# A change to a kernel

A Trainium2 kernel in Tile. Each change is traced through the code before it is run; then its result is given, and at the end why.

## The inputs

The reference program's inputs, by name, type and shape:

~~~text
x: float32 [8, 512, 2048]
ctx_4096: float32 [8, 512, 2048]
mask_Bx1x4096_ff1: float32 [8, 1, 2048]
g_xattn: float32 [1]
g_ffn: float32 [1]
L0_xattn_Wq: float32 [256, 512]
L0_xattn_bq: float32 [256]
L0_xattn_Wk: float32 [256, 512]
L0_xattn_bk: float32 [256]
L0_xattn_Wv: float32 [256, 512]
L0_xattn_bv: float32 [256]
L0_xattn_Wo: float32 [512, 256]
L0_xattn_bo: float32 [512]
L0_ffn_router_weight: float32 [64, 2048]
L0_ffn_router_bias: float32 [64]
L0_ffn_expert_bias: float32 [64, 2048]
~~~

## The kernel

This version passes the check below. Parts that the changes do not touch are left out, as marked.

~~~python
import math
from contextlib import ExitStack
import concourse.bass as bass
import concourse.tile as tile
from concourse import mybir
from concourse.masks import make_identity
from concourse._compat import with_exitstack
F32 = mybir.dt.float32
BF16 = mybir.dt.bfloat16
AF = mybir.ActivationFunctionType
ALU = mybir.AluOpType
AX = mybir.AxisListType
PSUM = bass.MemoryType.PSUM
P = 128
EPS = 1e-5
NEG = -1e9
def bf16_terms(value, n):
    import ml_dtypes
    terms = []
    for _ in range(n):
        t = float(ml_dtypes.bfloat16(value))
        terms.append(t)
# ... lines 23 to 46 left out
):
    nc = tc.nc
    B, D, S = x.shape
    DK = wqT.shape[1]
    E = eb.shape[0]
    H = 8
    DH = DK // H
    W = P
    NM = D // P
    NE = DK // P
    HR = P // DH
    CW = 512
    NCH = S // CW
    NPP = 2
    HW = NPP * W
    NH = CW // HW
    NK = S // P
    KC = CW // P
    NC = B * NCH
    NG = NC * NH
    SPB = NCH * NH
    SW = 512
    scale = 1.0 / math.sqrt(DH)
    const = ctx.enter_context(tc.tile_pool(name="const", bufs=1))
    work = ctx.enter_context(tc.tile_pool(name="work", bufs=2))
    small = ctx.enter_context(tc.tile_pool(name="small", bufs=2))
    ps_sc = ctx.enter_context(tc.tile_pool(name="ps_sc", bufs=1, space=PSUM))
    ps_tr = ctx.enter_context(tc.tile_pool(name="ps_tr", bufs=2, space=PSUM))
    ps_mm = ctx.enter_context(tc.tile_pool(name="ps_mm", bufs=2, space=PSUM))
    ctx.enter_context(tc.manual_schedule())
    def columns(ch):
        return slice((ch % NCH) * CW, (ch % NCH + 1) * CW)
    def rows_of(t, b, cs):
        return t[b, :, cs].rearrange("(m p) s -> p m s", p=P)
    raw, xn, cxs, mks, xr = {}, {}, {}, {}, {}
    def load_raw(b, i):
        m, j = i // (S // SW), i % (S // SW)
        t = work.tile([P, SW], F32, tag="raw", name=f"raw_{b}_{i}")
        nc.sync.dma_start(t, x[b, m * P : (m + 1) * P, j * SW : (j + 1) * SW])
        raw[b, i] = t
    def load_xn(ch):
        t = work.tile([P, NM, CW], F32, tag="xn", name=f"xn_{ch}")
        nc.sync.dma_start(t, rows_of(x, ch // NCH, columns(ch)))
        xn[ch] = t
    def load_cx(ch, h, queue=nc.sync):
        t = work.tile([P, NM, HW], F32, tag="cx", name=f"cx_{ch}_{h}")
        s0 = (ch % NCH) * CW + h * HW
        queue.dma_start(t, rows_of(c, ch // NCH, slice(s0, s0 + HW)))
        cxs[ch, h] = t
    def load_mask(ch):
        t = work.tile([P, CW], F32, tag="mk", name=f"mk_{ch}", bufs=4)
        nc.sync.dma_start(t, masks[ch // NCH, :, columns(ch)].to_broadcast([P, CW]))
        mks[ch] = t
    def load_xr(ch, queue=nc.sync):
        t = work.tile([P, NM, CW], F32, tag="xr", name=f"xr_{ch}", bufs=6)
        queue.dma_start(t, rows_of(x, ch // NCH, columns(ch)))
        xr[ch] = t
    wv_sb = const.tile([P, NM, DK], F32, name="wv_sb")
    wq_sb = const.tile([P, NM, DK], F32, name="wq_sb")
    wk_sb = const.tile([P, NM, DK], F32, name="wk_sb")
    wo_sb = const.tile([P, NE, D], F32, name="wo_sb")
    rw_sb = const.tile([P, NK, E], F32, name="rw_sb")
    eb_sb = const.tile([2 * E, S], F32, name="eb_sb")
    bv_sb = const.tile([P, DK], F32, name="bv_sb")
    rb_sb = const.tile([P, E], F32, name="rb_sb")
    bq_sb = const.tile([P, NE], F32, name="bq_sb")
    bk_sb = const.tile([P, NE], F32, name="bk_sb")
    bo_sb = const.tile([P, NM], F32, name="bo_sb")
    gates = const.tile([P, 2], F32, name="gates")
    for j in range(NCH):
        xr[j] = work.tile([P, NM, CW], F32, tag="xr", name=f"xr_{j}", bufs=6)
# ... lines 118 to 145 left out
    ident = const.tile([P, P], F32, name="ident")
    make_identity(nc, ident)
    ident2 = const.tile([P, E], F32, name="ident2")
    for i in range(2):
        nc.vector.tensor_copy(
            ident2[i * E : (i + 1) * E, :], ident[i * E : (i + 1) * E, i * E : (i + 1) * E]
        )
    ones = const.tile([P, P], F32, name="ones")
    nc.vector.memset(ones, 1.0)
    negw = const.tile([P, P], BF16, name="negw")
    nc.vector.memset(negw, 0.0)
    terms = bf16_terms(NEG, 3)
# ... lines 158 to 160 left out
    d1, d2 = slice(0, NM // 2), slice(NM // 2, NM)
    ws = [const.tile([P, NM // 2, DK], F32, name=f"ws{i}") for i in (1, 2, 4)]
# ... lines 163 to 171 left out
    half = const.tile([P, NM], F32, name="half")
    nc.vector.memset(half, -0.5)
    tgates = const.tile([P, 2], F32, name="tgates")
    rwsum = const.tile([P, E], F32, name="rwsum")
    spare = const.tile([P, 1], F32, name="spare")
    def table_of_exps():
        nc.scalar.activation(spare, half[:, 0:1], AF.Exp)
    st1, ln1, st2, lns, nmrs = {}, {}, {}, {}, {}
    def aggregate(st, n, name, m0=0, m1=NM):
        if name not in lns:
            lns[name] = (
                small.tile([P, NM, 2], F32, tag="mv", name=f"mv{name}", bufs=4),
                small.tile([P, NM], F32, tag="var", name=f"v{name}"),
                small.tile([P, NM], F32, tag="rstd", name=f"rs{name}", bufs=4),
                small.tile([P, NM], F32, tag="newton", name=f"y{name}"),
                small.tile([P, NM], F32, tag="nmean", name=f"nmean{name}", bufs=4),
            )
        mv, v, r = lns[name][:3]
        ms = slice(m0, m1)
        for m in range(m0, m1):
            nc.vector.bn_aggr(mv[:, m, :], st[:, m, :n, :])
        nc.vector.tensor_scalar(v[:, ms], mv[:, ms, 1], EPS, None, ALU.add)
        nc.gpsimd.tensor_tensor(r[:, ms], v[:, ms], half[:, ms], ALU.pow)
    def refine(name, m0=0, m1=NM):
        mv, v, r, y, nmean = lns[name]
        ms = slice(m0, m1)
        nc.vector.tensor_tensor(y[:, ms], r[:, ms], r[:, ms], ALU.mult)
        nc.vector.tensor_tensor(y[:, ms], y[:, ms], v[:, ms], ALU.mult)
        nc.vector.tensor_scalar(y[:, ms], y[:, ms], -0.5, 1.5, ALU.mult, ALU.add)
        nc.vector.tensor_tensor(r[:, ms], r[:, ms], y[:, ms], ALU.mult)
        nc.vector.tensor_scalar(nmean[:, ms], mv[:, ms, 0], -1.0, None, ALU.mult)
        if m1 == NM:
            del lns[name]
        return nmean, r
    def statistics(b, m, piece, x_):
        if b not in st1:
            st1[b] = small.tile([P, NM, S // 512, 6], F32, tag="st1", name=f"st1_{b}")
        nc.vector.bn_stats(st1[b][:, m, piece, :], x_)
    def stats_x(b, i):
        per = S // SW
        m, j = i // per, i % per
        t = raw.pop((b, i))
        for k in range(SW // 512):
            statistics(b, m, j * (SW // 512) + k, t[:, k * 512 : (k + 1) * 512])
    def norm(ch, ms=range(NM), engines=None):
        nmean, rs = ln1[ch // NCH]
        if ch // NCH not in nmrs and not engines:
            nmr = small.tile([P, NM], F32, tag="nmr", name=f"nmr_{ch}")
            nc.vector.tensor_tensor(nmr, nmean, rs, ALU.mult)
            nmrs[ch // NCH] = nmr
        source = xr[ch] if ch < NCH else xn[ch]
        if ch not in xn:
            xn[ch] = work.tile([P, NM, CW], F32, tag="xn", name=f"xn_{ch}")
        for m in ms:
            e = engines[m % 2] if engines else nc.scalar
            if e is nc.scalar:
                e.activation(
                    xn[ch][:, m, :], source[:, m, :], AF.Identity,
                    bias=nmrs[ch // NCH][:, m : m + 1], scale=rs[:, m : m + 1],
                )
                continue
            e.tensor_scalar(
                xn[ch][:, m, :], source[:, m, :], nmean[:, m : m + 1], rs[:, m : m + 1],
                ALU.add, ALU.mult,
            )
    xts = {}
    c1, c2 = slice(0, CW // 2), slice(CW // 2, CW)
    def sums_of_x(ch, k):
        b11, b12 = xn[ch][:, d1, c1], xn[ch][:, d1, c2]
        b21, b22 = xn[ch][:, d2, c1], xn[ch][:, d2, c2]
        if k == 0:
            xts[ch] = work.tile([P, 3, NM // 2, CW // 2], F32, tag="xt", name=f"xt_{ch}", bufs=1)
        t2, t3, t4 = (xts[ch][:, i, :, :] for i in range(3))
        if k == 0:
            nc.gpsimd.tensor_tensor(t3, b22, b12, ALU.subtract)
        elif k == 1:
            nc.gpsimd.tensor_tensor(t2, t3, b11, ALU.add)
        else:
            nc.gpsimd.tensor_tensor(b12, b12, b11, ALU.subtract)
            nc.gpsimd.tensor_tensor(t4, t2, b21, ALU.subtract)
    qss, kss, vTs, m01s, mnegs = {}, {}, {}, {}, {}
    def mask(ch):
        m01 = work.tile([P, CW], F32, tag="m01", name=f"m01_{ch}", bufs=1)
        nc.vector.tensor_scalar(m01, mks[ch], 0.0, scale, ALU.is_gt, ALU.mult)
        mneg = work.tile([P, CW], BF16, tag="mneg", name=f"mneg_{ch}")
        nc.vector.tensor_scalar(mneg, m01, 0.0, None, ALU.is_equal)
        m01s[ch], mnegs[ch] = m01, mneg
        qss[ch] = work.tile([P, NE, CW], F32, tag="qs", name=f"qs_{ch}")
        kss[ch] = work.tile([P, NE, CW], F32, tag="ks", name=f"ks_{ch}")
    late = []
    def product(shape, name, r=None):
        if late:
            late.append(late.pop(0))
            r = late[0]
        if r is not None:
            return ps_sc.tile(shape, F32, tag=f"sc{r}", name=name)
        return ps_mm.tile(shape, F32, tag="mm", name=name)
    def first_queries_and_keys():
        parts = [(w, e, product([P, CW], f"pf_{i}_{e}", NE * i + e))
                 for i, w in enumerate((wq_sb, wk_sb)) for e in range(NE)]
        for m0 in range(0, NM, 2):
            for i, (w, e, pt) in enumerate(parts):
                for m in (m0, m0 + 1):
                    nc.tensor.matmul(
                        pt, w[:, m, e * P : (e + 1) * P], xn[0][:, m, :],
                        start=(m == 0), stop=(m == NM - 1),
                    )
                if m0 == 0:
                    continue
                if i < NE:
                    nc.scalar.activation(
                        qss[0][:, e, :], pt, AF.Identity, bias=bq_sb[:, e : e + 1]
                    )
                else:
                    nc.vector.scalar_tensor_tensor(
                        kss[0][:, e, :], pt, bk_sb[:, e : e + 1], m01s[0], ALU.add, ALU.mult
                    )
            yield
    def queries_and_keys(ch, e, between):
        es = slice(e * P, (e + 1) * P)
        x_, t_ = xn[ch], xts[ch]
        q, k = qss[ch][:, e, :], kss[ch][:, e, :]
        bq_, bk_, m01 = bq_sb[:, e : e + 1], bk_sb[:, e : e + 1], m01s[ch]
        s1, s5, u2, u4 = (
            work.tile([P, CW // 2], F32, tag=t, name=f"{t}_{ch}_{e}", bufs=1)
            for t in ("s1", "s5", "u2", "u4")
        )
        banks = [product([P, 2, CW // 2], f"qk_{ch}_{e}_0")]
        def block(i, w_, xb):
            out_ = banks[i // 2][:, i % 2, :]
            for j in range(NM // 2):
                nc.tensor.matmul(
                    out_, w_[:, j, es], xb[:, j, :], start=(j == 0), stop=(j == NM // 2 - 1)
                )
            return out_
        p1 = block(0, w11, x_[:, d1, c1])
        p6 = block(1, ws2, t_[:, 0, :, :])
# ... lines 309 to 311 left out
        p2 = block(2, w12, x_[:, d2, c1])
        p5 = block(3, ws1, x_[:, d1, c2])
# ... lines 314 to 318 left out
        p7 = block(4, w21, t_[:, 1, :, :])
        p3 = block(5, ws4, x_[:, d2, c2])
        u3 = work.tile([P, CW // 2], F32, tag="s1", name=f"u3_{ch}_{e}", bufs=1)
        nc.vector.scalar_tensor_tensor(u3, p7, bq_, u2, ALU.add, ALU.add)
        nc.gpsimd.tensor_tensor(q[:, c2], u3, s5, ALU.add)
        nc.vector.scalar_tensor_tensor(k[:, c2], p3, bk_, u4, ALU.add, ALU.add)
        between(1)
        banks.append(product([P, 2, CW // 2], f"qk_{ch}_{e}_3"))
        p4 = block(6, w22, t_[:, 2, :, :])
        nc.vector.tensor_tensor(q[:, c1], p4, u3, ALU.add)
        nc.vector.tensor_tensor(k, k, m01, ALU.mult)
    pvs = {}
    def values(ch, h, i, r=None):
        if (ch, h) not in pvs:
            pvs[ch, h] = product([P, NPP, DK], f"pv_{ch}_{h}", r)
        cx, pv = cxs[ch, h], pvs[ch, h]
        for m in range(NM):
            nc.tensor.matmul(
                pv[:, i, :], cx[:, m, i * W : (i + 1) * W], wv_sb[:, m, :],
                start=(m == 0), stop=(m == NM - 1),
            )
    def values_out(ch, h):
        pv = pvs.pop((ch, h))
        del cxs[ch, h]
        vT = work.tile([P, NPP, DK], F32, tag="vT", name=f"vT_{ch}_{h}", bufs=4)
        nc.vector.tensor_tensor(vT, pv, bv_sb[:, None, :].to_broadcast([P, NPP, DK]), ALU.add)
        vTs[ch, h] = vT
    pairs = {}
    def scores(g):
        ch, h = g // NH, g % NH
        sc = [ps_sc.tile([P, NPP, NE, W], F32, tag=f"sc{r}", name=f"sc_{g}_{r}") for r in range(HR)]
        rows = [slice(r * DH, (r + 1) * DH) for r in range(HR)]
        bias = mnegs[ch][:, h * HW : (h + 1) * HW].rearrange("p (a w) -> p a w", w=W)
        for r in range(HR):
            nc.tensor.matmul(
                sc[r], negw[rows[r], :],
                bias[rows[r], :, None, :].to_broadcast([DH, NPP, NE, W]),
                start=True, stop=False,
            )
        for i in range(NPP):
            ws = slice(h * HW + i * W, h * HW + (i + 1) * W)
            for e in range(NE):
                for r in range(HR):
                    nc.tensor.matmul(
                        sc[r][:, i, e, :], qss[ch][rows[r], e, ws], kss[ch][rows[r], e, ws],
                        start=False, stop=(i == NPP - 1 and e == NE - 1),
                    )
        nmx = small.tile([P, HR, NPP, NE], F32, tag="nmx", name=f"nmx_{g}")
        at = [work.tile([P, H, W], F32, tag="at", name=f"at_{g}_{i}", bufs=4) for i in range(NPP)]
        rsum = small.tile([P, NPP, H], F32, tag="rsum", name=f"rsum_{g}")
        pairs[g] = {"sc": sc, "nmx": nmx, "at": at, "rsum": rsum, "atT": {}}
    def maxima(g, rs):
        p = pairs[g]
        for r in rs:
            nc.vector.tensor_reduce(p["nmx"][:, r, :, :], p["sc"][r], AX.X, ALU.max, negate=True)
    def exps(g, q):
        p = pairs[g]
        i = q // 2
        for r in (2 * (q % 2), 2 * (q % 2) + 1):
            for e in range(NE):
                h = e * HR + r
                nc.scalar.activation(
                    p["at"][i][:, h, :], p["sc"][r][:, i, e, :], AF.Exp,
                    bias=p["nmx"][:, r, i, e : e + 1], accum_out=p["rsum"][:, i, h : h + 1],
                )
    def divide(g, i, engine=None):
        p = pairs[g]
        rs = p["rsum"][:, i, :]
        nc.vector.reciprocal(rs, rs)
        (engine or nc.gpsimd).tensor_tensor(
            p["at"][i], p["at"][i], rs[:, :, None].to_broadcast([P, H, W]), ALU.mult
        )
    os_ = {}
    def turn(g, k):
        p = pairs[g]
        i, e = k // NE, k % NE
        if e == 0:
            p["atT"][i] = work.tile([P, H, W], F32, tag="atT", name=f"atT_{g}_{i}")
        pt = ps_tr.tile([P, HR, W], F32, tag="tr", name=f"pt_{g}_{k}")
        for r in range(HR):
            nc.tensor.transpose(pt[:, r, :], p["at"][i][:, e * HR + r, :], ident)
        p["pt"] = pt
    def turned(g, k):
        p = pairs[g]
        i, e = k // NE, k % NE
        nc.scalar.copy(p["atT"][i][:, e * HR : (e + 1) * HR, :], p.pop("pt"))
    def weigh(g):
        p = pairs[g]
        ch, hf = g // NH, g % NH
        if late:
            pa = product([P, NE, NPP, W], f"pa_{g}")
        else:
            pa = ps_tr.tile([P, NE, NPP, W], F32, tag="tr", name=f"pa_{g}")
        for i in range(NPP):
            for h in range(H):
                e, r = h // HR, h % HR
                nc.tensor.matmul(
                    pa[r * DH : (r + 1) * DH, e, i, :], vTs[ch, hf][:, i, h * DH : (h + 1) * DH],
                    p["atT"][i][:, h, :], start=True, stop=True,
                )
        p["pa"] = pa
    def weighed(g):
        ch, hf = g // NH, g % NH
        if hf == 0:
            os_[ch] = work.tile([P, NE, CW], F32, tag="o", name=f"o_{ch}")
        nc.scalar.copy(
            os_[ch][:, :, hf * HW : (hf + 1) * HW],
            pairs[g]["pa"].rearrange("p e i w -> p e (i w)"),
        )
        del pairs[g], vTs[ch, hf]
    x1T, lgT, pos, pls = {}, {}, {}, {}
    whole = slice(0, CW)
    halves = [slice(i * HW, (i + 1) * HW) for i in range(NH)]
    def gelu(ch, cs=whole):
        o = os_[ch][:, :, cs]
        nc.scalar.activation(o, o, AF.Gelu)
    def attend(ch, m, cs=whole, r=None):
        po = product([P, CW], f"po_{ch}_{m}_{cs.start}", r)
        for e in range(NE):
            nc.tensor.matmul(
                po[:, cs], wo_sb[:, e, m * P : (m + 1) * P], os_[ch][:, e, cs],
                start=(e == 0), stop=(e == NE - 1),
            )
        xc = xr[ch][:, m, cs]
        t = work.tile([P, CW], F32, tag="x1T", name=f"t_{ch}_{m}_{cs.start}", bufs=4)
        nc.vector.scalar_tensor_tensor(
            t[:, cs], po[:, cs], bo_sb[:, m : m + 1], mks[ch][:, cs], ALU.add, ALU.mult
        )
        nc.gpsimd.tensor_tensor(xc, t[:, cs], xc, ALU.add)
    st2n = {}
    def statistics2(ch, m, cs=whole):
        b = ch // NCH
        if b not in st2:
            st2[b] = small.tile([P, NM, NCH + 1, 6], F32, tag="st2", name=f"st2_{b}")
        n = st2n.get((b, m), 0)
        st2n[b, m] = n + 1
        nc.vector.bn_stats(st2[b][:, m, n, :], xr[ch][:, m, cs])
    def turn_x(ch, k):
        px = ps_tr.tile([P, NM, P], F32, tag="tr", name=f"px_{ch}_{k}")
        for m in range(NM):
            nc.tensor.transpose(px[:, m, :], xr[ch][:, m, k * P : (k + 1) * P], ident)
        t = work.tile([P, NM, P], F32, tag="x1T", name=f"x1T_{ch}_{k}", bufs=4)
        nc.scalar.copy(t, px)
        x1T[ch, k] = t
    def logits(ch):
        pl = product([P, D], f"pl_{ch}")
        for k in range(KC):
            rows = slice((k % 2) * E, (k % 2 + 1) * E)
            nc.tensor.matmul(
                pl[rows, :], rw_sb[:, (ch % NCH) * KC + k, :],
                x1T.pop((ch, k)).rearrange("p m d -> p (m d)"),
                start=(k < 2), stop=(k >= KC - 2),
            )
        pls[ch] = pl
    def logits_out(ch):
        b = ch // NCH
        pl = pls.pop(ch)
        if ch % NCH == 0:
            lgT[b] = work.tile([P, D], F32, tag="lgT", name=f"lgT_{b}", bufs=1)
            nc.vector.tensor_copy(lgT[b], pl)
        else:
            nc.vector.tensor_tensor(lgT[b], pl, lgT[b], ALU.add)
    experts = {}
    def gather(b):
        pg = ps_tr.tile([P, NM, E], F32, tag="tr", name=f"pg_{b}")
# ... lines 484 to 488 left out
        lg = small.tile([P, NM, E], F32, tag="lg", name=f"lg_{b}", bufs=1)
        nc.scalar.copy(lg, pg)
        experts[b]["lg"] = lg
    def choose(b):
        t = experts[b]
        lg, rs, nmean = t["lg"], t["rs"], t["nmean"]
        for m in range(NM):
            nc.vector.scalar_tensor_tensor(
                lg[:, m, :], rwsum, nmean[:, m : m + 1], lg[:, m, :], ALU.mult, ALU.add
            )
        for m in range(NM):
            nc.vector.scalar_tensor_tensor(
                lg[:, m, :], lg[:, m, :], rs[:, m : m + 1], rb_sb, ALU.mult, ALU.add
            )
        nm = small.tile([P, NM], F32, tag="nm", name=f"nm_{b}")
        nc.vector.tensor_reduce(nm, lg, AX.X, ALU.max, negate=True)
        es = small.tile([P, NM], F32, tag="es", name=f"es_{b}")
        t.update(es=es, nm=nm)
    def choose_exps(b):
        t = experts[b]
        lg, es, nm = t["lg"], t["es"], t["nm"]
        for m in range(NM):
            nc.scalar.activation(
                lg[:, m, :], lg[:, m, :], AF.Exp, bias=nm[:, m : m + 1],
                accum_out=es[:, m : m + 1],
            )
    def select(b):
        t = experts[b]
        lg, es = t["lg"], t["es"]
        nc.vector.reciprocal(es, es)
        nc.vector.tensor_tensor(lg, lg, es[:, :, None].to_broadcast([P, NM, E]), ALU.mult)
        top = small.tile([P, NM, 8], F32, tag="top", name=f"top_{b}")
        rest = small.tile([P, NM, E], F32, tag="rest", name=f"rest_{b}", bufs=1)
        for m in range(NM):
            nc.vector.max(top[:, m, :], lg[:, m, :])
        for m in range(NM):
            nc.vector.match_replace(rest[:, m, :], top[:, m, :], lg[:, m, :], 0.0)
        nc.vector.tensor_tensor(rest, lg, rest, ALU.subtract)
        a = small.tile([P, NM], F32, tag="xa", name=f"xa_{b}")
        d = small.tile([P, NM], F32, tag="xd", name=f"xd_{b}")
        nc.vector.tensor_reduce(a, top, AX.X, ALU.add)
        nc.vector.tensor_tensor(a, a, t["rs"], ALU.mult)
        nc.vector.tensor_scalar_mul(a, a, tgates[:, 1:2])
        nc.vector.tensor_tensor(d, a, t["nmean"], ALU.mult)
        nc.vector.tensor_scalar(a, a, 1.0, None, ALU.add)
        t.update(a=a, d=d, rest=rest)
    def turn_weights(b):
        t = experts[b]
        rest = t.pop("rest")
        wT = small.tile([P, NM // 2, P], F32, tag="wT", name=f"wT_{b}", bufs=1)
        pw = product([P, NM // 2, P], f"pw_{b}", None if late else 1)
        for mp in range(NM // 2):
            nc.tensor.transpose(
                pw[:, mp, :], rest[:, 2 * mp : 2 * mp + 2, :].rearrange("p m e -> p (m e)"), ident
            )
        nc.scalar.copy(wT, pw)
        t["wT"] = wT
    def scale_x(b, k, on_act=False):
        t = experts[b]
        j, mp = k // 2, k % 2
        for m in (2 * mp, 2 * mp + 1):
            xc = xr[b * NCH + j][:, m, :]
            a, d = t["a"][:, m : m + 1], t["d"][:, m : m + 1]
            if on_act:
                nc.scalar.activation(xc, xc, AF.Identity, bias=d, scale=a)
            else:
                nc.gpsimd.tensor_scalar(xc, xc, a, d, ALU.mult, ALU.add)
    def mix(b, k):
        t = experts[b]
        j, mp = k // 2, k % 2
        ch, js = b * NCH + j, slice(j * CW, (j + 1) * CW)
        pb = []
        for i in range(2):
            rows = slice(i * E, (i + 1) * E)
            pt = product([P, CW], f"pb_{b}_{k}_{i}")
            nc.tensor.matmul(pt, t["wT"][rows, mp, :], eb_sb[rows, js], start=True, stop=True)
            pb.append(pt)
        for i in range(2):
            xc = xr[ch][:, 2 * mp + i, :]
            nc.vector.tensor_tensor(xc, pb[i], xc, ALU.add)
        nc.sync.dma_start(
            rows_of(out, b, columns(ch))[:, 2 * mp : 2 * mp + 2, :],
            xr[ch][:, 2 * mp : 2 * mp + 2, :],
        )
        if mp == 1:
            del xr[ch]
    def first_statistics(m0):
        for m in (m0, m0 + 1):
# ... lines 577 to 588 left out
    pvs[1, 0] = ps_tr.tile([P, NPP, DK], F32, tag="tr", name="pv_1_0")
# ... lines 590 to 611 left out
    nc.vector.tensor_scalar_mul(bo_sb, bo_sb, tgates[:, 0:1])
    load_mask(1)
    NPIECE = NM * S // SW
    queue = [(b, i) for b in range(1, B) for i in range(NPIECE)]
    for i in range(2):
        load_raw(*queue.pop(0))
    def router_sums():
        pr = ps_tr.tile([P, E], F32, tag="tr", name="pr")
        for k in range(NK):
            nc.tensor.matmul(pr, ones, rw_sb[:, k, :], start=(k == 0), stop=(k == NK - 1))
        nc.scalar.copy(rwsum, pr)
    LAG = 12
    PER = NPIECE // SPB
    last = NC - 1
    pieces_left = [(b, i) for b in range(1, B) for i in range(NPIECE)]
    for g in range(NG - NH):
        ch, h = g // NH, g % NH
        even = h == 0
        nxt = ch + 1
        g1 = g - 1 if g >= 1 else None
        g2 = g - 2 if g >= 2 else None
        n_pieces = [4, 4, 4, 2, 2][g] if g < 5 else PER
        pieces = [pieces_left.pop(0) for _ in range(n_pieces) if pieces_left]
        mb, mk = (g - LAG) // SPB, (g - LAG) % SPB
        steps = [mk] if mb >= 0 else []
        xch = ch - 2 if even and ch >= 2 else None
        lch = ch - 2 if not even and ch >= 2 else None
        pch = ch - 1 if not even and ch >= 1 else None
        vals = [] if (nxt, h) == (1, 0) or nxt == last else [(nxt, h)]
        b4 = ch // NCH - 1
        fin = g % SPB if b4 >= 0 else None
        def turn_(k):
            if g1 is not None:
                turn(g1, k)
                turned(g1, k)
        def turn_x_(k):
            if xch is not None:
                turn_x(xch, k)
        if even:
            if nxt > 1:
                load_cx(nxt, 1)
            if nxt < last and nxt + 1 >= NCH:
                load_xn(nxt + 1)
        elif nxt < last:
            load_cx(nxt + 1, 0)
        if even and NCH <= ch - 1:
            load_xr(ch - 1)
        scores(g)
        if g2 is not None:
            weigh(g2)
            weighed(g2)
        maxima(g, (0, 1))
        maxima(g, (2, 3))
        def read_x(n):
            for b, i in pieces[:n]:
                stats_x(b, i)
                if queue:
                    load_raw(*queue.pop(0))
            del pieces[:n]
        if len(pieces) > PER:
            read_x(len(pieces) - PER)
        exps(g, 0)
        if even:
            if xch is not None:
                for m in (2, 3):
                    attend(xch, m)
                del os_[xch], mks[xch]
            exps(g, 1)
            exps(g, 2)
            mask(nxt)
            turn_(0)
            turn_(1)
            exps(g, 3)
            if fin != 4:
                for k in steps:
                    scale_x(mb, k)
            divide(g, 0)
            if g == 0:
                load_mask(2)
        else:
            exps(g, 1)
            if lch is not None:
                logits(lch)
                logits_out(lch)
            turn_(0)
            exps(g, 2)
            exps(g, 3)
            if fin == 5 and b4 + 2 < B:
                aggregate(st1.pop(b4 + 2), S // 512, f"1_{b4 + 2}")
            if g == 5:
                aggregate(st1.pop(1), S // 512, "1_1")
            for k in steps:
                scale_x(mb, k)
            divide(g, 0)
        def between(i):
            if even:
                turn_x_(i)
            elif i == 0:
                turn_(1)
                if fin == 3:
                    gather(b4)
                if pch is not None:
                    gelu(pch)
            else:
                turn_(2)
                if pch is not None and nxt < last:
                    load_mask(nxt + 1)
        queries_and_keys(nxt, h, between)
        if fin == 5 and b4 + 2 < B:
            ln1[b4 + 2] = refine(f"1_{b4 + 2}")
        if g == 5:
            ln1[1] = refine("1_1")
        if fin == 3:
            choose(b4)
        divide(g, 1)
        if not even and nxt < last:
            if (nxt + 1) % NCH == 0:
                norm(nxt + 1)
            sums_of_x(nxt + 1, 0)
        if fin == 4:
            select(b4)
        def stats():
            if even and xch is not None:
                for m in range(NM):
                    statistics2(xch, m)
            read_x(len(pieces))
        if fin != 4:
            stats()
        if fin == 2:
            aggregate(st2.pop(b4), NCH, f"2_{b4}")
        if even:
            turn_x_(2)
            for c_, h_ in vals:
                values(c_, h_, 0, 0)
                turn_(2)
                values(c_, h_, 1)
            if not vals:
                turn_(2)
            if nxt < last and (nxt + 1) % NCH:
                norm(nxt + 1, (0, 1))
            for c_, h_ in vals:
                values_out(c_, h_)
            if fin == 4:
                stats()
            turn_x_(3)
            if fin == 4:
                turn_weights(b4)
            turn_(3)
            if nxt < last and (nxt + 1) % NCH:
                norm(nxt + 1, (2, 3))
            if fin == 4:
                for k in steps:
                    scale_x(mb, k)
            if fin == 2:
                nmean, rs = refine(f"2_{b4}")
                experts[b4] = {"nmean": nmean, "rs": rs}
        else:
            turn_(3)
            if pch is not None:
                table_of_exps()
            if fin == 3:
                choose_exps(b4)
            for c_, h_ in vals:
                values(c_, h_, 0, 0)
                values(c_, h_, 1)
                values_out(c_, h_)
            if pch is not None:
                for m in (0, 1):
                    attend(pch, m, r=m + 1)
            if nxt < last:
                sums_of_x(nxt + 1, 1)
                sums_of_x(nxt + 1, 2)
        if g == 1:
            router_sums()
            nc.gpsimd.tensor_scalar_mul(wo_sb, wo_sb, tgates[:, 0:1])
        if g == 3:
            nc.gpsimd.tensor_scalar_mul(eb_sb, eb_sb, tgates[:, 1:2])
        for k in steps:
            mix(mb, k)
    z, b, h0 = last, B - 1, NG - NH
    load_xr(z - 1)
    scores(h0)
    weigh(h0 - 2)
    weighed(h0 - 2)
    maxima(h0, (0, 1))
    maxima(h0, (2, 3))
    exps(h0, 0)
    for m in (2, 3):
        attend(z - 2, m)
    for k in (2, 3):
        scale_x(b - 1, k)
    exps(h0, 1)
    divide(h0, 0)
    turn(h0 - 1, 0)
    turned(h0 - 1, 0)
    values(z, 0, 0)
    turn(h0 - 1, 1)
    turned(h0 - 1, 1)
    values(z, 0, 1)
    values_out(z, 0)
    exps(h0, 2)
    exps(h0, 3)
    divide(h0, 1)
    turn_x(z - 2, 0)
    values(z, 1, 0)
    turn_x(z - 2, 1)
    values(z, 1, 1)
    values_out(z, 1)
    for m in range(NM):
        statistics2(z - 2, m)
    turn(h0 - 1, 2)
    turned(h0 - 1, 2)
    turn_x(z - 2, 2)
    mix(b - 1, 2)
    turn(h0 - 1, 3)
    turned(h0 - 1, 3)
    turn_x(z - 2, 3)
    mix(b - 1, 3)
    load_xr(z)
    g = h0 + 1
    scores(g)
    weigh(g - 2)
    weighed(g - 2)
    maxima(g, (0, 1))
    maxima(g, (2, 3))
    logits(z - 2)
    logits_out(z - 2)
    exps(g, 0)
    for k in (0, 1):
        turn(g - 1, k)
        turned(g - 1, k)
    exps(g, 1)
    divide(g, 0)
    for k in (2, 3):
        turn(g - 1, k)
        turned(g - 1, k)
    exps(g, 2)
    for k in (4, 5, 6, 7):
        scale_x(b - 1, k)
    mix(b - 1, 4)
    weigh(g - 1)
    weighed(g - 1)
    exps(g, 3)
    divide(g, 1)
    for k in (0, 1):
        turn(g, k)
        turned(g, k)
    gelu(z - 1)
    mix(b - 1, 5)
    for k in (2, 3):
        turn(g, k)
        turned(g, k)
    late += [0, 1, 2, 3, None, None]
    weigh(g)
    weighed(g)
    gelu(z)
    mix(b - 1, 6)
    for m in range(NM):
        attend(z - 1, m)
    mix(b - 1, 7)
    for k in range(KC):
        attend(z, k)
        turn_x(z - 1, k)
    table_of_exps()
    logits(z - 1)
    logits_out(z - 1)
    for m in range(NM):
        statistics2(z - 1, m)
        statistics2(z, m)
    for k in range(KC):
        turn_x(z, k)
    aggregate(st2.pop(b), NCH, f"2_{b}")
    logits(z)
    logits_out(z)
    nmean, rs = refine(f"2_{b}")
    experts[b] = {"nmean": nmean, "rs": rs}
    gather(b)
    choose(b)
    choose_exps(b)
    select(b)
    turn_weights(b)
    for k in range(2 * NCH):
        scale_x(b, k, k % 2 == 0)
    for k in range(2 * NCH):
        mix(b, k)
_TRANSPOSED = ["L0_xattn_Wq", "L0_xattn_Wk", "L0_xattn_Wv", "L0_xattn_Wo", "L0_ffn_router_weight"]
_INS = [
    "x", "ctx_4096", "mask_Bx1x4096_ff1", "g_xattn", "g_ffn",
# ... lines 900 to 903 left out
_OUT = ((8, 512, 2048), "float32")
def kernel(**inputs):
# ... lines 906 to 910 left out
    for name in _INS:
# ... lines 912 to 914 left out
        args.append(
            nc.dram_tensor(f"in_{name}", a.shape, mybir.dt.from_np(a.dtype), kind="ExternalInput").ap()
        )
    shape, dtype = _OUT
    res = nc.dram_tensor(
# ... lines 920 to 926 left out
~~~

## The check

Each version is built for the chip and then run in the instruction-level simulator with its race detector on. The run must end, and the outputs must be finite and agree with the reference within bounds. A version can fail by a data race, a semaphore race, a deadlock, NaN or inf, wrong values, a read of memory that it has not written, or a refusal by the build. The simulator fills memory that was never written with NaN and refuses most reads of bytes that still belong to an earlier tile. Tile gives a tile its slot at its first write; tiles of one tag take their slots in the order in which the code first writes them, while other ready work may be reordered; a deadlock over slots is found when the kernel is built.

## Change 1, to the kernel above

~~~diff
--- before.py
+++ after.py
@@ -94,7 +94,7 @@
         queue.dma_start(t, rows_of(c, ch // NCH, slice(s0, s0 + HW)))
         cxs[ch, h] = t
     def load_mask(ch):
-        t = work.tile([P, CW], F32, tag="mk", name=f"mk_{ch}", bufs=4)
+        t = work.tile([P, CW], F32, tag="mk", name=f"mk_{ch}", bufs=3)
         nc.sync.dma_start(t, masks[ch // NCH, :, columns(ch)].to_broadcast([P, CW]))
         mks[ch] = t
     def load_xr(ch, queue=nc.sync):
@@ -150,8 +150,6 @@
         nc.vector.tensor_copy(
             ident2[i * E : (i + 1) * E, :], ident[i * E : (i + 1) * E, i * E : (i + 1) * E]
         )
-    ones = const.tile([P, P], F32, name="ones")
-    nc.vector.memset(ones, 1.0)
     negw = const.tile([P, P], BF16, name="negw")
     nc.vector.memset(negw, 0.0)
     terms = bf16_terms(NEG, 3)
@@ -256,6 +254,7 @@
         mneg = work.tile([P, CW], BF16, tag="mneg", name=f"mneg_{ch}")
         nc.vector.tensor_scalar(mneg, m01, 0.0, None, ALU.is_equal)
         m01s[ch], mnegs[ch] = m01, mneg
+    def new_queries_and_keys(ch):
         qss[ch] = work.tile([P, NE, CW], F32, tag="qs", name=f"qs_{ch}")
         kss[ch] = work.tile([P, NE, CW], F32, tag="ks", name=f"ks_{ch}")
     late = []
@@ -267,6 +266,7 @@
             return ps_sc.tile(shape, F32, tag=f"sc{r}", name=name)
         return ps_mm.tile(shape, F32, tag="mm", name=name)
     def first_queries_and_keys():
+        new_queries_and_keys(0)
         parts = [(w, e, product([P, CW], f"pf_{i}_{e}", NE * i + e))
                  for i, w in enumerate((wq_sb, wk_sb)) for e in range(NE)]
         for m0 in range(0, NM, 2):
@@ -288,10 +288,12 @@
                     )
             yield
     def queries_and_keys(ch, e, between):
+        if e == 0:
+            new_queries_and_keys(ch)
         es = slice(e * P, (e + 1) * P)
         x_, t_ = xn[ch], xts[ch]
         q, k = qss[ch][:, e, :], kss[ch][:, e, :]
-        bq_, bk_, m01 = bq_sb[:, e : e + 1], bk_sb[:, e : e + 1], m01s[ch]
+        bq_, bk_ = bq_sb[:, e : e + 1], bk_sb[:, e : e + 1]
         s1, s5, u2, u4 = (
             work.tile([P, CW // 2], F32, tag=t, name=f"{t}_{ch}_{e}", bufs=1)
             for t in ("s1", "s5", "u2", "u4")
@@ -326,7 +328,7 @@
         banks.append(product([P, 2, CW // 2], f"qk_{ch}_{e}_3"))
         p4 = block(6, w22, t_[:, 2, :, :])
         nc.vector.tensor_tensor(q[:, c1], p4, u3, ALU.add)
-        nc.vector.tensor_tensor(k, k, m01, ALU.mult)
+        nc.vector.tensor_tensor(k, k, m01s[ch], ALU.mult)
     pvs = {}
     def values(ch, h, i, r=None):
         if (ch, h) not in pvs:
@@ -343,6 +345,68 @@
         vT = work.tile([P, NPP, DK], F32, tag="vT", name=f"vT_{ch}_{h}", bufs=4)
         nc.vector.tensor_tensor(vT, pv, bv_sb[:, None, :].to_broadcast([P, NPP, DK]), ALU.add)
         vTs[ch, h] = vT
+    wt = [const.tile([P, NM // 2, P], F32, name=f"wt{i}") for i in (2, 3, 4)]
+    wt2, wt3, wt4 = wt
+    e1, e2 = slice(0, P), slice(P, DK)
+    v11, v12, v21, v22 = wv_sb[:, d1, e1], wv_sb[:, d1, e2], wv_sb[:, d2, e1], wv_sb[:, d2, e2]
+    def sums_of_wv():
+        nc.gpsimd.tensor_tensor(wt3, v22, v12, ALU.subtract)
+        nc.gpsimd.tensor_tensor(v12, v12, v11, ALU.subtract)
+        nc.gpsimd.tensor_tensor(wt2, v22, v12, ALU.subtract)
+        nc.gpsimd.tensor_tensor(wt4, v21, wt2, ALU.subtract)
+        nc.vector.tensor_tensor(bv_sb[:, e2], bv_sb[:, e2], bv_sb[:, e1], ALU.subtract)
+    css = {}
+    def sums_of_c(ch):
+        a11, a21, a22 = cxs[ch, 0][:, d1, :], cxs[ch, 1][:, d1, :], cxs[ch, 1][:, d2, :]
+        t1, t2 = css[ch] = [
+            work.tile([P, NM // 2, HW], F32, tag=f"cs{i}", name=f"cs{i}_{ch}", bufs=1)
+            for i in (1, 2)
+        ]
+        nc.gpsimd.tensor_tensor(t1, a21, a22, ALU.add)
+        nc.gpsimd.tensor_tensor(t2, t1, a11, ALU.subtract)
+        nc.gpsimd.tensor_tensor(a21, a11, a21, ALU.subtract)
+    def values_by_seven(ch, between, banks=range(4)):
+        banks = list(banks)
+        c0, c1_ = cxs[ch, 0], cxs[ch, 1]
+        t1, t2 = css.pop(ch)
+        vt = []
+        for h in range(NH):
+            vTs[ch, h] = work.tile([P, NPP, DK], F32, tag="vT", name=f"vT_{ch}_{h}", bufs=4)
+            vt.append(vTs[ch, h])
+        s1, s5, u2, u4 = (
+            work.tile([P, NPP, P], F32, tag=t, name=f"v{t}_{ch}", bufs=1)
+            for t in ("s1", "s5", "u2", "u4")
+        )
+        def pair(*ops):
+            pv = product([P, len(ops), NPP, P], f"pv_{ch}_{len(banks)}", banks.pop(0))
+            for n, (a, w_) in enumerate(ops):
+                for i in range(NPP):
+                    for j in range(NM // 2):
+                        nc.tensor.matmul(
+                            pv[:, n, i, :], a[:, j, i * W : (i + 1) * W], w_[:, j, :],
+                            start=(j == 0), stop=(j == NM // 2 - 1),
+                        )
+            return [pv[:, n, :, :] for n in range(len(ops))]
+        bias = [bv_sb[:, None, e].to_broadcast([P, NPP, P]) for e in (e1, e2)]
+        p1, p6 = pair((c0[:, d1, :], v11), (t2, wt2))
+        nc.vector.tensor_tensor(s1, p1, bias[0], ALU.add)
+        nc.vector.tensor_tensor(u2, p6, s1, ALU.add)
+        nc.gpsimd.tensor_tensor(t2, c0[:, d2, :], t2, ALU.subtract)
+        between(0)
+        p2, p5 = pair((c0[:, d2, :], v21), (t1, v12))
+        nc.vector.tensor_tensor(vt[0][:, :, e1], p2, s1, ALU.add)
+        nc.vector.tensor_tensor(s5, p5, bias[1], ALU.add)
+        nc.gpsimd.tensor_tensor(u4, u2, s5, ALU.add)
+        between(1)
+        p7, p3 = pair((c1_[:, d1, :], wt3), (t2, v22))
+        u3 = work.tile([P, NPP, P], F32, tag="s1", name=f"vu3_{ch}", bufs=1)
+        nc.vector.tensor_tensor(u3, p7, u2, ALU.add)
+        nc.vector.tensor_tensor(vt[0][:, :, e2], p3, u4, ALU.add)
+        nc.gpsimd.tensor_tensor(vt[1][:, :, e2], u3, s5, ALU.add)
+        between(2)
+        (p4,) = pair((c1_[:, d2, :], wt4))
+        nc.vector.tensor_tensor(vt[1][:, :, e1], p4, u3, ALU.add)
+        del cxs[ch, 0], cxs[ch, 1]
     pairs = {}
     def scores(g):
         ch, h = g // NH, g % NH
@@ -420,7 +484,8 @@
     def weighed(g):
         ch, hf = g // NH, g % NH
         if hf == 0:
-            os_[ch] = work.tile([P, NE, CW], F32, tag="o", name=f"o_{ch}")
+            tag, bufs = ("o", 1) if ch < NC - 1 else ("cx", 2)
+            os_[ch] = work.tile([P, NE, CW], F32, tag=tag, name=f"o_{ch}", bufs=bufs)
         nc.scalar.copy(
             os_[ch][:, :, hf * HW : (hf + 1) * HW],
             pairs[g]["pa"].rearrange("p e i w -> p e (i w)"),
@@ -432,7 +497,7 @@
     def gelu(ch, cs=whole):
         o = os_[ch][:, :, cs]
         nc.scalar.activation(o, o, AF.Gelu)
-    def attend(ch, m, cs=whole, r=None):
+    def attend(ch, m, cs=whole, r=None, engine=None):
         po = product([P, CW], f"po_{ch}_{m}_{cs.start}", r)
         for e in range(NE):
             nc.tensor.matmul(
@@ -444,7 +509,7 @@
         nc.vector.scalar_tensor_tensor(
             t[:, cs], po[:, cs], bo_sb[:, m : m + 1], mks[ch][:, cs], ALU.add, ALU.mult
         )
-        nc.gpsimd.tensor_tensor(xc, t[:, cs], xc, ALU.add)
+        (engine or nc.gpsimd).tensor_tensor(xc, t[:, cs], xc, ALU.add)
     st2n = {}
     def statistics2(ch, m, cs=whole):
         b = ch // NCH
@@ -543,17 +608,18 @@
             )
         nc.scalar.copy(wT, pw)
         t["wT"] = wT
-    def scale_x(b, k, on_act=False):
+    def scale_x(b, k, rows=range(2), engine=None):
         t = experts[b]
         j, mp = k // 2, k % 2
-        for m in (2 * mp, 2 * mp + 1):
+        for i in rows:
+            m = 2 * mp + i
             xc = xr[b * NCH + j][:, m, :]
             a, d = t["a"][:, m : m + 1], t["d"][:, m : m + 1]
-            if on_act:
+            if engine is nc.scalar:
                 nc.scalar.activation(xc, xc, AF.Identity, bias=d, scale=a)
             else:
-                nc.gpsimd.tensor_scalar(xc, xc, a, d, ALU.mult, ALU.add)
-    def mix(b, k):
+                (engine or nc.gpsimd).tensor_scalar(xc, xc, a, d, ALU.mult, ALU.add)
+    def mix(b, k, engines=(nc.vector,) * 2):
         t = experts[b]
         j, mp = k // 2, k % 2
         ch, js = b * NCH + j, slice(j * CW, (j + 1) * CW)
@@ -565,7 +631,11 @@
             pb.append(pt)
         for i in range(2):
             xc = xr[ch][:, 2 * mp + i, :]
-            nc.vector.tensor_tensor(xc, pb[i], xc, ALU.add)
+            add = pb[i]
+            if engines[i] is nc.gpsimd:
+                add = work.tile([P, CW], F32, tag="x1T", name=f"pbs_{b}_{k}", bufs=4)
+                nc.scalar.copy(add, pb[i])
+            engines[i].tensor_tensor(xc, add, xc, ALU.add)
         nc.sync.dma_start(
             rows_of(out, b, columns(ch))[:, 2 * mp : 2 * mp + 2, :],
             xr[ch][:, 2 * mp : 2 * mp + 2, :],
@@ -616,6 +686,8 @@
     for i in range(2):
         load_raw(*queue.pop(0))
     def router_sums():
+        ones = work.tile([P, P], F32, tag="u4", name="ones", bufs=1)
+        nc.vector.memset(ones, 1.0)
         pr = ps_tr.tile([P, E], F32, tag="tr", name="pr")
         for k in range(NK):
             nc.tensor.matmul(pr, ones, rw_sb[:, k, :], start=(k == 0), stop=(k == NK - 1))
@@ -634,10 +706,9 @@
         pieces = [pieces_left.pop(0) for _ in range(n_pieces) if pieces_left]
         mb, mk = (g - LAG) // SPB, (g - LAG) % SPB
         steps = [mk] if mb >= 0 else []
-        xch = ch - 2 if even and ch >= 2 else None
-        lch = ch - 2 if not even and ch >= 2 else None
+        xch = ch - 2 if ch >= 2 else None
         pch = ch - 1 if not even and ch >= 1 else None
-        vals = [] if (nxt, h) == (1, 0) or nxt == last else [(nxt, h)]
+        vch = ch if even and ch >= 2 else None
         b4 = ch // NCH - 1
         fin = g % SPB if b4 >= 0 else None
         def turn_(k):
@@ -647,52 +718,49 @@
         def turn_x_(k):
             if xch is not None:
                 turn_x(xch, k)
+        def read_x(n):
+            for b, i in pieces[:n]:
+                stats_x(b, i)
+                if queue:
+                    load_raw(*queue.pop(0))
+            del pieces[:n]
         if even:
             if nxt > 1:
-                load_cx(nxt, 1)
+                load_mask(nxt)
             if nxt < last and nxt + 1 >= NCH:
                 load_xn(nxt + 1)
-        elif nxt < last:
-            load_cx(nxt + 1, 0)
-        if even and NCH <= ch - 1:
-            load_xr(ch - 1)
+            if NCH <= ch - 1:
+                load_xr(ch - 1)
+        elif nxt >= 2:
+            for i in range(NH):
+                load_cx(nxt, i)
         scores(g)
         if g2 is not None:
             weigh(g2)
             weighed(g2)
         maxima(g, (0, 1))
         maxima(g, (2, 3))
-        def read_x(n):
-            for b, i in pieces[:n]:
-                stats_x(b, i)
-                if queue:
-                    load_raw(*queue.pop(0))
-            del pieces[:n]
         if len(pieces) > PER:
             read_x(len(pieces) - PER)
         exps(g, 0)
         if even:
-            if xch is not None:
-                for m in (2, 3):
-                    attend(xch, m)
-                del os_[xch], mks[xch]
+            turn_(0)
+            turn_(1)
             exps(g, 1)
             exps(g, 2)
-            mask(nxt)
-            turn_(0)
-            turn_(1)
-            exps(g, 3)
+            if vch is not None:
+                sums_of_c(vch)
             if fin != 4:
                 for k in steps:
                     scale_x(mb, k)
-            divide(g, 0)
-            if g == 0:
-                load_mask(2)
         else:
             exps(g, 1)
-            if lch is not None:
-                logits(lch)
-                logits_out(lch)
+            if xch is not None:
+                logits(xch)
+                logits_out(xch)
+                if fin != 3:
+                    for m in range(NM):
+                        statistics2(xch, m)
             turn_(0)
             exps(g, 2)
             exps(g, 3)
@@ -704,8 +772,12 @@
                 scale_x(mb, k)
             divide(g, 0)
         def between(i):
-            if even:
-                turn_x_(i)
+            if even and i == 0:
+                turn_x_(0)
+                exps(g, 3)
+                mask(nxt)
+            elif even:
+                turn_x_(1)
             elif i == 0:
                 turn_(1)
                 if fin == 3:
@@ -714,51 +786,49 @@
                     gelu(pch)
             else:
                 turn_(2)
-                if pch is not None and nxt < last:
-                    load_mask(nxt + 1)
         queries_and_keys(nxt, h, between)
+        if even:
+            divide(g, 0)
         if fin == 5 and b4 + 2 < B:
             ln1[b4 + 2] = refine(f"1_{b4 + 2}")
         if g == 5:
             ln1[1] = refine("1_1")
         if fin == 3:
             choose(b4)
-        divide(g, 1)
-        if not even and nxt < last:
-            if (nxt + 1) % NCH == 0:
-                norm(nxt + 1)
-            sums_of_x(nxt + 1, 0)
+        if not even:
+            divide(g, 1)
+            if nxt < last:
+                if (nxt + 1) % NCH == 0:
+                    norm(nxt + 1)
+                sums_of_x(nxt + 1, 0)
         if fin == 4:
             select(b4)
-        def stats():
-            if even and xch is not None:
+        if even:
+            def between_values(i):
+                if i == 0:
+                    turn_(2)
+                    if nxt < last and (nxt + 1) % NCH:
+                        norm(nxt + 1, (0, 1))
+                elif i == 1:
+                    turn_x_(2)
+                else:
+                    turn_x_(3)
+            if vch is not None:
+                values_by_seven(vch, between_values)
+            else:
+                for i in range(3):
+                    between_values(i)
+            divide(g, 1)
+            if fin == 2:
                 for m in range(NM):
                     statistics2(xch, m)
-            read_x(len(pieces))
-        if fin != 4:
-            stats()
-        if fin == 2:
-            aggregate(st2.pop(b4), NCH, f"2_{b4}")
-        if even:
-            turn_x_(2)
-            for c_, h_ in vals:
-                values(c_, h_, 0, 0)
-                turn_(2)
-                values(c_, h_, 1)
-            if not vals:
-                turn_(2)
-            if nxt < last and (nxt + 1) % NCH:
-                norm(nxt + 1, (0, 1))
-            for c_, h_ in vals:
-                values_out(c_, h_)
-            if fin == 4:
-                stats()
-            turn_x_(3)
+                aggregate(st2.pop(b4), NCH, f"2_{b4}")
             if fin == 4:
                 turn_weights(b4)
             turn_(3)
             if nxt < last and (nxt + 1) % NCH:
                 norm(nxt + 1, (2, 3))
+            read_x(len(pieces))
             if fin == 4:
                 for k in steps:
                     scale_x(mb, k)
@@ -771,13 +841,11 @@
                 table_of_exps()
             if fin == 3:
                 choose_exps(b4)
-            for c_, h_ in vals:
-                values(c_, h_, 0, 0)
-                values(c_, h_, 1)
-                values_out(c_, h_)
-            if pch is not None:
-                for m in (0, 1):
-                    attend(pch, m, r=m + 1)
+            if g == 1:
+                for i in range(NPP):
+                    values(1, 1, i, 0)
+                values_out(1, 1)
+            read_x(len(pieces))
             if nxt < last:
                 sums_of_x(nxt + 1, 1)
                 sums_of_x(nxt + 1, 2)
@@ -786,114 +854,134 @@
             nc.gpsimd.tensor_scalar_mul(wo_sb, wo_sb, tgates[:, 0:1])
         if g == 3:
             nc.gpsimd.tensor_scalar_mul(eb_sb, eb_sb, tgates[:, 1:2])
+            sums_of_wv()
         for k in steps:
             mix(mb, k)
+        if pch is not None:
+            for m in range(NM):
+                attend(pch, m, r=m if m < 2 else None)
+            del os_[pch], mks[pch]
     z, b, h0 = last, B - 1, NG - NH
     load_xr(z - 1)
+    for k in (2, 3):
+        scale_x(b - 1, k)
+    sums_of_c(z)
     scores(h0)
     weigh(h0 - 2)
     weighed(h0 - 2)
     maxima(h0, (0, 1))
     maxima(h0, (2, 3))
     exps(h0, 0)
-    for m in (2, 3):
-        attend(z - 2, m)
-    for k in (2, 3):
-        scale_x(b - 1, k)
+    for k in (0, 1):
+        turn(h0 - 1, k)
+        turned(h0 - 1, k)
     exps(h0, 1)
-    divide(h0, 0)
-    turn(h0 - 1, 0)
-    turned(h0 - 1, 0)
-    values(z, 0, 0)
-    turn(h0 - 1, 1)
-    turned(h0 - 1, 1)
-    values(z, 0, 1)
-    values_out(z, 0)
     exps(h0, 2)
-    exps(h0, 3)
-    divide(h0, 1)
     turn_x(z - 2, 0)
-    values(z, 1, 0)
+    mix(b - 1, 2)
     turn_x(z - 2, 1)
-    values(z, 1, 1)
-    values_out(z, 1)
-    for m in range(NM):
-        statistics2(z - 2, m)
-    turn(h0 - 1, 2)
-    turned(h0 - 1, 2)
-    turn_x(z - 2, 2)
-    mix(b - 1, 2)
-    turn(h0 - 1, 3)
-    turned(h0 - 1, 3)
-    turn_x(z - 2, 3)
     mix(b - 1, 3)
     load_xr(z)
+    divide(h0, 0)
+    exps(h0, 3)
+    for k in (2, 3):
+        turn(h0 - 1, k)
+        turned(h0 - 1, k)
+        turn_x(z - 2, k)
+    def at_half(i):
+        if i != 1:
+            return
+        g = h0 + 1
+        scores(g)
+        weigh(g - 2)
+        weighed(g - 2)
+        maxima(g, (0, 1))
+        maxima(g, (2, 3))
+        exps(g, 0)
+        exps(g, 1)
+    values_by_seven(z, at_half, banks=[None] * 4)
     g = h0 + 1
-    scores(g)
-    weigh(g - 2)
-    weighed(g - 2)
-    maxima(g, (0, 1))
-    maxima(g, (2, 3))
+    divide(h0, 1)
     logits(z - 2)
     logits_out(z - 2)
-    exps(g, 0)
     for k in (0, 1):
         turn(g - 1, k)
         turned(g - 1, k)
-    exps(g, 1)
+    exps(g, 2)
     divide(g, 0)
     for k in (2, 3):
         turn(g - 1, k)
         turned(g - 1, k)
-    exps(g, 2)
-    for k in (4, 5, 6, 7):
-        scale_x(b - 1, k)
-    mix(b - 1, 4)
+    exps(g, 3)
+    gelu(z - 1)
+    divide(g, 1, nc.vector)
     weigh(g - 1)
     weighed(g - 1)
-    exps(g, 3)
-    divide(g, 1)
+    for m in range(NM):
+        statistics2(z - 2, m)
+    late += [0, 1, 2, 3, None, None]
     for k in (0, 1):
         turn(g, k)
         turned(g, k)
-    gelu(z - 1)
-    mix(b - 1, 5)
+    for m in (0, 1):
+        attend(z - 1, m)
     for k in (2, 3):
         turn(g, k)
         turned(g, k)
-    late += [0, 1, 2, 3, None, None]
     weigh(g)
     weighed(g)
     gelu(z)
-    mix(b - 1, 6)
+    for m in (2, 3):
+        attend(z - 1, m)
+    table_of_exps()
+    attend(z, 0, engine=nc.vector)
+    attend(z, 1, engine=nc.vector)
     for m in range(NM):
-        attend(z - 1, m)
-    mix(b - 1, 7)
-    for k in range(KC):
-        attend(z, k)
+        statistics2(z - 1, m)
+    for k in (0, 1):
         turn_x(z - 1, k)
-    table_of_exps()
+    attend(z, 2, engine=nc.vector)
+    for k in (2, 3):
+        turn_x(z - 1, k)
+    attend(z, 3, engine=nc.vector)
+    xz = work.tile([P, KC, NM, P], F32, tag="xn", name="xz")
+    def turn_last(m):
+        px = ps_tr.tile([P, KC, P], F32, tag="tr", name=f"px_{z}_m{m}")
+        for k in range(KC):
+            nc.tensor.transpose(px[:, k, :], xr[z][:, m, k * P : (k + 1) * P], ident)
+        nc.scalar.copy(xz[:, :, m, :], px)
+    for m in (0, 1):
+        turn_last(m)
+        statistics2(z, m)
     logits(z - 1)
     logits_out(z - 1)
-    for m in range(NM):
-        statistics2(z - 1, m)
+    for m in (2, 3):
+        turn_last(m)
         statistics2(z, m)
     for k in range(KC):
-        turn_x(z, k)
+        x1T[z, k] = xz[:, k, :, :]
     aggregate(st2.pop(b), NCH, f"2_{b}")
     logits(z)
     logits_out(z)
+    for k in (4, 5, 6, 7):
+        scale_x(b - 1, k)
     nmean, rs = refine(f"2_{b}")
     experts[b] = {"nmean": nmean, "rs": rs}
     gather(b)
     choose(b)
+    for k in (4, 5):
+        mix(b - 1, k)
     choose_exps(b)
     select(b)
+    for k in (6, 7):
+        mix(b - 1, k)
     turn_weights(b)
+    by_vector, by_gpsimd = ((0, 0),), ((1, 0), (2, 0), (3, 0), (4, 0), (5, 0), (6, 0))
     for k in range(2 * NCH):
-        scale_x(b, k, k % 2 == 0)
-    for k in range(2 * NCH):
-        mix(b, k)
+        for i in range(2):
+            scale_x(b, k, (i,), nc.vector if (k, i) in by_vector
+                    else nc.gpsimd if (k, i) in by_gpsimd else nc.scalar)
+        mix(b, k, (nc.vector, nc.gpsimd if 2 <= k <= 5 else nc.vector))
 _TRANSPOSED = ["L0_xattn_Wq", "L0_xattn_Wk", "L0_xattn_Wv", "L0_xattn_Wo", "L0_ffn_router_weight"]
 _INS = [
     "x", "ctx_4096", "mask_Bx1x4096_ff1", "g_xattn", "g_ffn",
~~~

### Trace

1. The diff, in order:
 - `mk` goes from 4 buffers to 3; the const tile `ones` goes, and returns in `router_sums` under tag `u4`.
 - Allocation of `qs`/`ks` moves from `mask` into `new_queries_and_keys`; the mask is read later as `m01s[ch]`.
 - New: `wt2..4`, `sums_of_wv` (rewrites `wv_sb`, `bv_sb`), `sums_of_c` (tags `cs1`, `cs2`), and `values_by_seven` on `sc0..3` or `mm`.
 - `o` has one buffer; the last chunk's `o` takes tag `cx`.
 - `attend`, `scale_x` and `mix` get an engine; `mix` may copy PSUM to an `x1T` tile for GpSimd.
 - The loop moves mask loads, context loads, statistics, attend, exps, divide. The tail is reordered and gains `xz` (tag `xn`) and `turn_last`.

2. Constants: NCH=4, NC=32, NG=64, NM=4; one-bank tiles `[P, NPP, DK]` and `wt` of width P give DK=256, NE=2, HR=4, E=64. The loop runs g=0..61, last=31.

3. Are the seven products right? A11, A12 are c0's d halves and A21, A22 c1's. `t1`=A21+A22, `t2`=t1−A11, a21 becomes A11−A21, later `t2`=A12−t2. Weights: wt3=B22−B12 (before v12 changes), v12=B12−B11, wt2=B22−v12, wt4=B21−wt2. Then p1+p2=C11, u2=p1+p6, u3=u2+p7, u4=u2+p5, p3+u4=C12, u3+p5=C22. The textbook C21 is u3 minus A22(wt2−B21), which equals u3+p4. Bias: s1 carries b1 and s5 carries b2−b1, so the four outputs carry b1, b2, b1, b2. The algebra holds.

4. Does anything read the old weights after `sums_of_wv` at g=3? The last printed direct use is `values(1, 1, i, 0)` and `values_out(1, 1)` at g=1. `vch` first exists at g=4 (ch=2). Closed by `if g == 1:` against `vch = ch if even and ch >= 2`.

5. Legality of the new operands. GpSimd has no PSUM access according to the Trainium skill's PSUM page. The GpSimd additions read `u2`, `s5`, `u3`, `t1`, `t2` and context tiles, all SBUF. `mix` does `nc.scalar.copy(add, pb[i])` before GpSimd adds `add`. Vector operations take one PSUM tensor each.

6. PSUM groups in `pair`: [P,2,2,128] fp32 is 2048 bytes, one bank. Four groups of two matmuls run one after another, each closed before the next `start`. The same page says `first_mm` clears bits and not data, so finished blocks stay.

7. Are banks sc0..3 free when `values_by_seven` takes them? At even g, `exps(g, 3)` runs in `between(0)`, inside `queries_and_keys`, ahead of it; `turn_weights` uses sc1 after it. At odd g, `exps(g, 3)` precedes the attends on sc0, sc1. In the tail `banks=[None] * 4` uses `mm`, because `at_half(1)` refills sc0..3 with scores(63); exps(62,3) came earlier. No overlap.

8. Context slots (2). At odd g, both halves of nxt>=2 are loaded; they are used at the following even step. g=3 loads chunk 2 after (1,1) was consumed at g=1; g=61 loads chunk 31 after chunk 30 was consumed at g=60. `o_31` is first written by `weighed(62)`, after `values_by_seven(31)`. `o` with one buffer: o_ch starts at g=2ch+2, and `attend(pch, m)` for o_(ch−1) ended at g=2ch+1. Both fit.

9. Masks (3): at g=2ch, chunk ch+1 is loaded while ch−1 and ch live; ch−2 was last read by attend at g=2ch−1. `mask(nxt)` now runs in `between(0)` of e=0; `m01s[ch]` is read after `between(1)`. Lines of `queries_and_keys`, including where `between(0)` sits, are left out. m01 (one buffer) is overwritten after `queries_and_keys(ch, 1)` at g−1.

10. Values, scores, output: `vTs[ch, h]` is made at g=2ch and weighed at 2ch+2 and 2ch+3; four slots suffice. `s1` is read by the `vt[0]` e1 addition before `u3` takes its slot. `ones` takes `u4` after `queries_and_keys(1, 1)`, and its matmuls end before g=2. Lines that might still use the old `ones` name are left out; no printed one does.

11. Statistics: odd steps handle chunk ch−2, attended at g−2. For a batch's last chunk the odd step fin=3 is skipped and fin=2 does it instead, just before `aggregate`. At g=10, chunk 3 is counted, attended at g=9; chunks 0..2 were counted at g=5, 7, 9. The tail counts 29, 30, 31 and g=61 counted 28. Four entries each. `st1` for batch 1: 4+4+4+2+2=16 pieces by g=4, aggregated at g=5.

12. Space, net change: wt +3072, cs +4096, mk −2048, ones −512, o −4096, so +512 bytes. Added up in bytes, small tiles rounded to 32: const 40672 (five 4096 weights, eb 8192, ws 6144, wt 3072, the rest 2784), work 165888 (xr 49152, xn 16384, at 16384, six tags of 8192 for 49152: cx, qs, ks, vT, atT, x1T, and raw, mk, xt, m01, mneg, s1/s5/u2/u4, cs, o, lgT 34816), small 6144. Total 212704, against about 208 KiB. It fits by only about 100 bytes on the printed tiles; left-out allocations could eat that, and cannot be judged.

13. Tail slots of `x1T` (4). First writes go: t(31,0), t(31,1), x1T(30,0), x1T(30,1), t(31,2), x1T(30,2), x1T(30,3), t(31,3). When t(31,3) wants a slot, are all four held by chunk 30 until `logits(z - 1)`, later in the code? Yes. So the vector queue stalls at attend(31,3) until the tensor queue reaches logits(30). Between them the tensor engine has attend(31,3)'s matmuls and `turn_last(0)`, `turn_last(1)`.

14. Is that a cycle? `turn_last(0)` and `(1)` read `xr[z][:, 0]` and `[:, 1]`, written by vector in attend(31,0) and (31,1), ahead of the stall. Their `tr` slots and `xz` are freed and filled by ScalarE copies. `logits(30)` takes the sixth-entry rotation of `late`: the products run sc1, sc2, sc3, mm, mm, sc0, sc1, sc2, sc3, then mm, whose old tile attend(30,2) was read earlier by vector. `statistics2(z, 0)` sits behind the stall but no tensor instruction before logits(30) needs it. So the matmuls release the slots and vector resumes: a stall rather than a loop.

15. `xz` is complete before use: m=0..3 are all written before `logits(z)`. Its slot is free because `xn` ended at g=61. `xr`: load_xr(30) needs chunk 24, finished by mix at g=61; load_xr(31) follows mix(6,3), which frees 25. `wT` (one buffer): mix(6,7) precedes `turn_weights(7)`. `xa` and `xd` with two slots hold batches 6 and 7.

16. Final loop: scale before mix for each k; engines (0,0) vector, (1..6,0) GpSimd, others ScalarE. `pbs` tiles take `x1T` slots after logits(30) released them, and names are unique because only i=1 copies. Every write precedes the output DMA in Tile's tracking.

17. Weighing: no fault follows from the printed lines. The riskiest new access is the first write of t(31,3) with four `x1T` slots held; `logits(z - 1)`, reachable without later vector work, closes it. The remaining doubt is the thin space margin and the builder's handling of that slot wait. The forecast is a pass.

Verdict before the run: it passes the check (chance of passing: 69 in 100).

### Result

The version passed the check.

## Why change 1 passed

A near version was refused by the build:

~~~text
ValueError: I-14485 (InstTensorTensor): ins[0], tensor 'pb_7_2_1_14482', is in PSUM, which the Pool engine (nc.gpsimd) cannot read or write, and the compiler refuses it. Issue this instruction on nc.vector or nc.scalar, or give it a tensor in SBUF
  line 1006, in kernel: flamingo_gated_kernel(tc, *args, res)
  line 979, in flamingo_gated_kernel: mix(b, k, (nc.vector, nc.gpsimd if 2 <= k <= 6 else nc.vector))
  line 633, in mix: engines[i].tensor_tensor(xc, pb[i], xc, ALU.add)
~~~

From that version to this one:

~~~diff
--- before.py
+++ after.py
@@ -485,5 +485,6 @@
         ch, hf = g // NH, g % NH
         if hf == 0:
-            os_[ch] = work.tile([P, NE, CW], F32, tag="o", name=f"o_{ch}", bufs=1)
+            tag, bufs = ("o", 1) if ch < NC - 1 else ("cx", 2)
+            os_[ch] = work.tile([P, NE, CW], F32, tag=tag, name=f"o_{ch}", bufs=bufs)
         nc.scalar.copy(
             os_[ch][:, :, hf * HW : (hf + 1) * HW],
@@ -631,5 +632,9 @@
         for i in range(2):
             xc = xr[ch][:, 2 * mp + i, :]
-            engines[i].tensor_tensor(xc, pb[i], xc, ALU.add)
+            add = pb[i]
+            if engines[i] is nc.gpsimd:
+                add = work.tile([P, CW], F32, tag="x1T", name=f"pbs_{b}_{k}", bufs=4)
+                nc.scalar.copy(add, pb[i])
+            engines[i].tensor_tensor(xc, add, xc, ALU.add)
         nc.sync.dma_start(
             rows_of(out, b, columns(ch))[:, 2 * mp : 2 * mp + 2, :],
@@ -972,10 +977,10 @@
         mix(b - 1, k)
     turn_weights(b)
-    by_vector, by_gpsimd = ((0, 0), (3, 0), (5, 0)), ((1, 0), (2, 0))
+    by_vector, by_gpsimd = ((0, 0),), ((1, 0), (2, 0), (3, 0), (4, 0), (5, 0), (6, 0))
     for k in range(2 * NCH):
         for i in range(2):
             scale_x(b, k, (i,), nc.vector if (k, i) in by_vector
                     else nc.gpsimd if (k, i) in by_gpsimd else nc.scalar)
-        mix(b, k, (nc.vector, nc.gpsimd if 2 <= k <= 6 else nc.vector))
+        mix(b, k, (nc.vector, nc.gpsimd if 2 <= k <= 5 else nc.vector))
 _TRANSPOSED = ["L0_xattn_Wq", "L0_xattn_Wk", "L0_xattn_Wv", "L0_xattn_Wo", "L0_ffn_router_weight"]
 _INS = [
~~~

It holds because the new GpSimd add in `mix` never gets a PSUM operand. `pb` holds tiles from `product`, whose pools `ps_sc` and `ps_mm` are both made with `space=PSUM`, and the last loop passes `nc.gpsimd` for the second row when `2 <= k <= 5`.

For that engine `nc.scalar.copy(add, pb[i])` first moves the product into an SBUF tile from `work`, tag `x1T`, and `engines[i].tensor_tensor(xc, add, xc, ALU.add)` then reads only SBUF. On Vector, `add` stays `pb[i]`, so that instruction has one PSUM input and `xc` in SBUF.

The near version had `engines[i].tensor_tensor(xc, pb[i], xc, ALU.add)` with no copy. Its message names `ins[0]`, tensor `pb_7_2_1_14482`: batch 7, k=2, i=1, the first pair for which its call chose GpSimd. At k=2 the passing call still chooses GpSimd, so the copy, not the shortened range, removes this refusal.

The deciding rule, that GpSimd cannot read or write PSUM, comes from the message; the Trainium skill's PSUM page states the same. The copies use the four `x1T` slots, whose last holders are consumed before this loop, by `logits(z - 1)` or by the Vector adds in `attend`.

The trace in hindsight. The forecast was right. Step 5 decided it: it names GpSimd's lack of PSUM access and quotes the copy, the line that the near version lacked when the message refused its PSUM operand. Step 17 ranked the `x1T` slot wait as the riskiest access instead; steps 13 and 14 trace that wait soundly, and the pass agrees.

The recount of step 12 gives 40672 + 165888 + 6144 = 212704, as stated.

The pass settles for the build and simulator the open doubts about space (step 12), the slot wait (step 14) and the left-out lines on which steps 9 and 10 leaned: parts of `queries_and_keys`, and any remaining use of the old `ones`. It settles nothing about the chip.

To carry over. When a change moves an elementwise add on a matmul product to GpSimd, check that every operand is an SBUF tile, and that a ScalarE or Vector copy out of PSUM comes first with a free slot to land in.
